# A change to a kernel

A Trainium2 kernel in raw Bass. Each change is traced through the code before it is run; then its result is given, and at the end why.

## The inputs

From the reference program:

~~~python
kernel_name = 'mk_metaformer_d1_conv_nhwc256_r2_9c6d52'
~~~

The reference program's inputs, by name, type and shape:

~~~text
x: float32 [1, 256, 64, 128]
L0_conv_protein_pair: float32 [1, 256, 256, 64]
L0_conv_compound_pair: float32 [1, 64, 64, 64]
L0_conv_z_mask: float32 [1, 256, 64, 1]
L0_conv_ln_w: float32 [128]
L0_conv_ln_b: float32 [128]
L0_conv_lnc_w: float32 [64]
L0_conv_lnc_b: float32 [64]
L0_conv_gate_w: float32 [128, 64]
L0_conv_gate_b: float32 [64]
L0_conv_lin_w: float32 [128, 64]
L0_conv_lin_b: float32 [64]
L0_conv_eg_w: float32 [128, 128]
L0_conv_eg_b: float32 [128]
L0_conv_as_w: float32 [64, 128]
L0_conv_as_b: float32 [128]
L0_ffn_Wr: float32 [128, 8]
L0_ffn_br: float32 [8]
L0_ffn_ln_g: float32 [8, 128]
L0_ffn_ln_b: float32 [8, 128]
L0_ffn_W1: float32 [8, 128, 512]
L0_ffn_b1: float32 [8, 512]
L0_ffn_W2: float32 [8, 512, 128]
L0_ffn_b2: float32 [8, 128]
~~~

## The kernel

This version passes the check below. Parts that the changes do not touch are left out, as marked.

~~~python
import numpy as np
import concourse.bass as bass
from concourse import mybir
from contextlib import ExitStack
f32 = mybir.dt.float32
bf16 = mybir.dt.bfloat16
ALU = mybir.AluOpType
ACT = mybir.ActivationFunctionType
AX = mybir.AxisListType
P = 128
NP, NC, E, C = 256, 64, 128, 64
IC = NP // P
TG = 4
GROUPS = IC * NC // TG
# ... lines 15 to 31 stand in the diff
BATCHES = ((0, 0, NC), (1, 0, SPLIT), (1, SPLIT, NC))
AHEAD = 7
BIG = 3.0e38
f16 = mybir.dt.float16
i32 = mybir.dt.int32
u32 = mybir.dt.uint32
def pipeline(eng, count, unroll, stages, depth=2, before=None, after=None):
    longest = max(max(lag) if isinstance(lag, tuple) else lag for lag, _ in stages)
    peel = -(-(longest + depth) // unroll)
    def step(n, u, top):
        for lag, stage in stages:
            if isinstance(lag, tuple):
                at_work = [not isinstance(n, int) or 0 <= n - l < top for l in lag]
                if any(at_work):
                    stage(n, u, at_work)
                continue
            if isinstance(n, int) and not 0 <= n - lag < top:
                continue
            stage(n - lag, (u - lag) % unroll)
    for n in range(peel * unroll):
        if before and n % unroll == 0:
            before(n)
        step(n, n % unroll, count)
    if after:
        assert after[0] >= count - 1
    with eng.Fori(peel, count // unroll) as t:
        if before:
            before(t * unroll)
        for u in range(unroll):
            step(t * unroll + u, u, count)
    if after and after[0] == count - 1:
        after[1]()
    for n in range(count, count + longest):
        if before and n % unroll == 0:
            before(n)
# ... lines 67 to 72 stand in the diff
            eng.wait_ge(sem, base)
# ... lines 74 to 80 stand in the diff
        def sem(name):
            return ctx.enter_context(nc.semaphore(name))
        PPb = sb("PPb", [P, P, IC * C])
# ... lines 84 to 88 left out
        rows = sb("rows", [P, NC, ROW])
        xr = rows[:, :, :].rearrange("p j r -> p (j r)")[:, 0:8 * TG * E].rearrange("p (s t e) -> p s t e", s=8, t=TG)
        work = sb("work", [P, 5632])
# ... lines 92 to 116 left out
        ones3 = sb("ones3", [3, P], bf16)
        ident = sb("ident", [P, P])
        K8 = sb("K8", [P, NE])
# ... lines 120 to 122 left out
        brow = ABTf[0:1, 1024:1408].bitcast(bf16).rearrange("p (r n) -> p r n", r=3)
        brow2 = ABTf[0:1, 1408:1792].bitcast(bf16).rearrange("p (r n) -> p r n", r=3)
# ... lines 125 to 162 stand in the diff
        W1s = flat[:, 8192:12288].rearrange("p (e h) -> p e h", e=NE)
        W2s = flat[:, 12288:16384].rearrange("p (e k d) -> p e k d", e=NE, k=HC)
        b1r = CPz[0:1, :, :].rearrange("p c j -> p (c j)")
# ... lines 166 to 190 stand in the diff
            "w_loaded v_setup p_setup t_setup b3_dma cp_loaded cp_done "
# ... lines 192 to 194 left out
            "x1T_psum x1T_copied x1_kept logit_psum logit_done "
# ... lines 196 to 202 stand in the diff
        g_loaded = [sem(f"g_loaded{u}") for u in range(4)]
        pp_loaded = [sem(f"pp_loaded{u}") for u in range(IC)]
# ... lines 205 to 212 stand in the diff
        block = ctx.enter_context(nc.Block())
        x3 = x.rearrange("o (p h) j e -> (o h) p j e", p=P)
        g4 = g_dram.rearrange("p (n q) -> p n q", n=GROUPS)
        NW = 17
        out_rows = out.rearrange("o i j e -> (o i j) e")
        @block.sync
        def _(sp):
# ... lines 220 to 235 left out
            def pp_piece(h, n):
                sp.dma_start(PPb[:, bass.ds(n * 8, 8), :], ppv[:, h, bass.ds(n * 8, 8), :]).then_inc(pp_loaded[h], 16)
            xg = x3.rearrange("h p (n t) e -> h p n (t e)", t=TG)
            cpv = cp.rearrange("o j k c -> k (o j) c")
            def load_x(n, u):
                wait_reuse(sp, s.x_norm, n, 8)
                wait_reuse(sp, s.x_norm2, n, 8)
                sp.dma_start(xr[:, u, :, :].rearrange("p t e -> p (t e)"),
                             xg[bass.ds(n // GH, 1), :, bass.ds(n % GH, 1), :].rearrange("h p n q -> p (h n q)")).then_inc(x_loaded[u], 16)
                if u % 2:
                    pp_piece(0, n // 2)
                if u % 4 == 0:
                    for q in range(2):
# ... lines 249 to 255 stand in the diff
                        sp.wait_ge(g_stored[v], 16 * (GROUPS // 4))
                else:
                    sp.wait_ge(s.tail_done, 1)
                sp.wait_ge(s.blk_done, 8 * (h + 1))
                def load_gates(n, u):
                    wait_reuse(sp, s.x1_kept, n, 4, GH * h)
                    wait_reuse(sp, s.x1T_psum, n, 4, GH * h)
                    sp.dma_start(gr[:, u, :, :].rearrange("p t e -> p (t e)"),
                                 g4[:, bass.ds(n + GH * h, 1), :].rearrange("p a q -> p (a q)")).then_inc(g_loaded[u], 16)
                    sp.dma_start(xk[:, u, :, :].rearrange("p t e -> p (t e)"),
                                 xg[h:h + 1, :, bass.ds(n, 1), :].rearrange("h p n q -> p (h n q)")).then_inc(g_loaded[u], 16)
# ... lines 267 to 270 left out
            sp.dma_start(W1s, W1.rearrange("e d h -> d e h")).then_inc(fw_loaded, 16)
            sp.dma_start(W2s, W2.rearrange("e (k p) d -> p e k d", p=P)).then_inc(fw_loaded, 16)
            sp.dma_start(b1r, b1.rearrange("(o e) d -> o (e d)", o=1)).then_inc(fw_loaded, 16)
# ... lines 274 to 311 stand in the diff
            pool.memset(meanw[:, :], 1.0 / P).then_inc(s.p_setup, 1)
            pool.memset(run[:, :], 0.0).then_inc(s.p_setup, 1)
            pool.wait_ge(s.p_setup, 11)
            pool.affine_select(out=ident[:, :], in_=ident[:, :], compare_op=ALU.not_equal, fill=1.0,
                               base=0, pattern=[[-1, P]], channel_multiplier=1).then_inc(s.p_setup, 1)
            pool.tensor_copy(K8[:, :], K8i).then_inc(s.p_setup, 1)
            pool.tensor_copy(IG[:, :], IGi[:, :]).then_inc(s.p_setup, 1)
            pool.tensor_copy(tau[:, :], taui[:, :]).then_inc(s.p_setup, 1)
            pool.affine_select(out=tri[:, :], in_=tri[:, :], compare_op=ALU.is_ge, fill=0.0,
                               base=-1, pattern=[[1, P]], channel_multiplier=-1).then_inc(s.p_setup, 1)
# ... lines 322 to 335 left out
            for h in range(IC):
# ... lines 337 to 362 left out
                else:
# ... lines 364 to 368 left out
                    for i in range(STEPS):
# ... lines 370 to 374 left out
                        if i >= GH:
# ... lines 376 to 405 stand in the diff
            for r in range(3):
                act.dma_start(zb3[r:r + 1, :], brow[:, r, :]).then_inc(s.b3_dma, 16)
                act.dma_start(ab3[r:r + 1, :], brow2[:, r, :]).then_inc(s.b3_dma, 16)
            def norm_x(n, u):
# ... lines 410 to 412 left out
                for t in (2, 3):
                    i = act.activation(zh[:, g, t, :], xr[:, u, t, :], ACT.Identity, bias=shift[:, w, g, t - 2:t - 1],
                                       scale=rs2[:, w, g * TG + t:g * TG + t + 1])
# ... lines 416 to 439 left out
            for h in range(IC):
# ... lines 441 to 475 left out
                def weights(b):
                    _, j0, j1 = BATCHES[b]
# ... lines 478 to 485 left out
                if h:
# ... lines 487 to 492 left out
                    act.activation(gbT, ps[7][:, 0:2 * NE], ACT.Copy).then_inc(s.gb_kept, 1)
                    act.wait_ge(s.gb_kept, 1)
                    for e in range(NE):
                        a = act.activation(Am[:, e, :], ident[:, :], ACT.Identity, bias=gbT[:, NE + e:NE + e + 1], scale=gbT[:, e:e + 1])
                    a.then_inc(s.am_done, 1)
                weights(2 * h)
# ... lines 499 to 516 stand in the diff
            dve.memset(asz[:, :, :], 0.0).then_inc(s.v_setup, 1)
# ... lines 518 to 526 left out
            dve.tensor_tensor(rowv[:, 3, 0:E], ps[1][0:1, 0:E], rowv[:, 1, 0:E], ALU.add).then_inc(s.v_setup, 1)
# ... lines 528 to 589 left out
            dve.wait_ge(s.p_setup, 16)
            dve.tensor_scalar(gbM[:, 0:NE], ident[0:2 * NE, 0:NE], SCALE, None, ALU.mult)
            dve.tensor_tensor(gbM[:, NE:], ident[0:2 * NE, NE:2 * NE], ident[0:2 * NE, 0:NE], ALU.subtract).then_inc(s.gbM_step, 1)
            dve.wait_ge(s.gbM_step, 1)
# ... lines 594 to 600 stand in the diff
            def choose(b):
                h, j0, j1 = BATCHES[b]
                nj, c = j1 - j0, choices[b]
                tails = [TAIL * b]
                def tail(i):
                    i.then_inc(s.tail, 1)
                    tails[0] += 1
                    dve.wait_ge(s.tail, tails[0])
                over = lambda a, shape: a.rearrange("p (t o) -> p t o", o=1).broadcast_to(shape)
# ... lines 610 to 617 left out
                for r in range(2):
# ... lines 619 to 622 left out
                    if r == 0:
                        tail(dve.tensor_tensor(c.oh, k8, bc(c.m12[:, S1, :]), ALU.is_equal))
                        tail(dve.scalar_tensor_tensor(L[:, j0:j1, :], c.oh, -BIG, L[:, j0:j1, :], ALU.mult, ALU.add))
                dve.tensor_tensor(c.m12[:, DL, :], c.m12[:, M2, :], c.m12[:, M1, :], ALU.subtract)
# ... lines 627 to 641 stand in the diff
                tail(dve.tensor_copy(tot[:, :], c.rank[:, :, nj - 1:nj].rearrange("p g o -> p (g o)")))
                dve.tensor_scalar(c.base, IG[:, :], float(CAP), -1.0, ALU.mult, ALU.add)
                sh, dv = (rows[:, j0:j1, q:q + 1].rearrange("p j o -> p (j o)") for q in (SH, RS))
                tail(dve.tensor_tensor(sh, sh, dv, ALU.mult))
                dve.tensor_tensor(c.base, c.base, run[:, :], ALU.add)
# ... lines 647 to 662 stand in the diff
                dve.tensor_scalar(rows[:, j0:j1, WLO:WHI + 1], rows[:, j0:j1, WLO:WHI + 1], 1.0 / SCALE, None, ALU.mult).then_inc(s.tail_done, 1)
            for h in range(IC):
                dve.wait_ge(s.blk_copied, 8 * h + 8)
                g0 = GH * h
# ... lines 667 to 702 left out
                def deviations(i, u, at_work):
# ... lines 704 to 707 left out
                    if at_work[1]:
                        at = bass.ds((i - X1LAG - 1) * TG, TG)
# ... lines 710 to 720 left out
                def gate_b(n, u4):
                    dve.wait_ge(s.as_done, n + (1 + g0))
# ... lines 723 to 725 left out
                    dve.wait_ge(s.as_mul, n + (1 + g0))
                    dve.tensor_tensor(gr[:, u4, :, :], gr[:, u4, :, :], xk[:, u4, :, :], ALU.add).then_inc(s.x1_done, 1)
# ... lines 728 to 731 left out
            def step(i):
# ... lines 733 to 770 stand in the diff
                i = dve.scalar_tensor_tensor(W2h[:, e, 1, :, :], W2s[:, e, :, :], SCALE, W2h[:, e, 0, :, :], ALU.mult, ALU.subtract)
# ... lines 772 to 776 left out
            for r in range(3):
                fstep(dve.tensor_copy(b2p[:, r, :], b2s))
# ... lines 779 to 812 stand in the diff
            pe.wait_ge(s.p_setup, 16)
# ... lines 814 to 832 left out
                i.then_inc(s.proj_done, 1)
# ... lines 834 to 842 stand in the diff
                        pe.wait_ge(s.blk_done, 8 * h)
# ... lines 844 to 873 left out
                g0 = GH * h
# ... lines 875 to 895 left out
                def logit(n, u):
                    pe.wait_ge(s.x1T_copied, n + (1 + g0))
                    wait_reuse(pe, s.logit_done, n, 1, g0)
# ... lines 899 to 906 left out
                    pe.wait_ge(s.gb_kept, 1)
# ... lines 908 to 915 stand in the diff
                if e >= 4:
                    pe.wait_ge(s.f_step, 2 + e - 4)
                pe.matmul(ps[e % 4][:, :], Am[:, e, :], W1s[:, e, :], start=True, stop=False)
                pe.matmul(ps[e % 4][:, :], mean16, b1r[:, e * H:(e + 1) * H], start=False, stop=True).then_inc(s.ft_setup, 1)
# ... lines 920 to 972 stand in the diff
    nc = bacc.Bacc("TRN2", target_bir_lowering=False, num_devices=1)
    arrays, args = {}, []
    for name in INS:
# ... lines 976 to 987 stand in the diff
    + ["L0_ffn_" + n for n in "Wr br ln_g ln_b W1 b1 W2 b2".split()]
~~~

## The check

Each version is built for the chip and then run in the instruction-level simulator with its race detector on. The run must end, and the outputs must be finite and agree with the reference within bounds. A version can fail by a data race, a semaphore race, a deadlock, NaN or inf, wrong values, a read of memory that it has not written, or a refusal by the build. The simulator fills memory that was never written with NaN and refuses most reads of bytes that still belong to an earlier tile. The race detector takes semaphore waits and drains, with what follows from them, as order. Queue order serves between TensorE's matmuls and transposes, except in the row-tile case below; on another engine it does not order a compute instruction's write after an earlier compute instruction's read, whatever the distance. It also counts as data races, when nothing orders them, two engines on one PSUM bank and 32-partition quadrant, reads included; two matmuls from different row tiles of one tiling mode into one bank and quadrant; and two Pool instructions in which different Q7 cores both read or both write the same 16 partitions, the cores being counted from each operand's start partition. A wait on an engine's compute instruction covers its earlier compute instructions. Most reads of SBUF or PSUM bytes last written under another tensor's name are refused, padding included.

## Change 1, to the kernel above

~~~diff
--- before.py
+++ after.py
@@ -15,17 +15,19 @@
 GH = GROUPS // IC
 NE, D, H = 8, 128, 512
 HC = H // P
-NPAIR = NE * (NE - 1) // 2
 N = NP * NC
-RB = 2
-TR = RB * P
-CAP = N + TR
-CT = CAP // TR
-RING = 4
-TILES = -(-((N + NPAIR * (TR - 1)) // TR) // RING) * RING
+LISTS = 2
+NG = LISTS * NE
+CAP = N + P
+CT = CAP // P
+HALVES = 2
+RING = 6
+CUT = -(-((N + (NE - 1) * (P - 1)) // P) // HALVES)
+TILES = LISTS * CUT
 SCALE = 16.0
 ROW = D + 8
-R1, RS, SH, WLO, WHI, TOK = range(D, D + 6)
+ROW2 = ROW + D
+R1, RS, SH, WLO, WHI, TOK, POS = range(D, D + 7)
 X1LAG = 4
 STEPS = GH + X1LAG
 SPLIT = 28
@@ -67,6 +69,30 @@
         step(n, n % unroll, count)
         if after and after[0] == n:
             after[1]()
+def two_lists(eng, stages, depth, before=None):
+    longest = max(lag for lag, _ in stages)
+    def step(n, u):
+        for lag, stage in stages:
+            if isinstance(n, int) and not 0 <= n - lag < TILES:
+                continue
+            stage(n - lag, (u - lag) % RING, int(n - lag >= CUT) if isinstance(n, int) else now[0])
+    def single(n0, n1):
+        for n in range(n0, n1):
+            if before and n % RING == 0:
+                before(n)
+            step(n, n % RING)
+    now = [0]
+    at = 0
+    for now[0], start, end in ((0, longest + depth, CUT), (1, CUT + longest, TILES)):
+        first, last = -(-start // RING), end // RING
+        single(at, first * RING)
+        with eng.Fori(first, last) as t:
+            if before:
+                before(t * RING)
+            for u in range(RING):
+                step(t * RING + u, u)
+        at = last * RING
+    single(at, TILES + longest)
 def wait_reuse(eng, sem, n, depth, base=0):
     if isinstance(n, int) and n < depth:
         if base:
@@ -74,7 +100,7 @@
         return
     eng.wait_ge(sem, n + (base - depth + 1))
 def build(nc, x, pp, cp, z_mask, ln_w, ln_b, lnc_w, lnc_b, gate_w, gate_b, lin_w, lin_b, eg_w, eg_b,
-          as_w, as_b, Wr, br, ffn_g, ffn_b, W1, b1, W2, b2, pairs, out, g_dram, row_dram):
+          as_w, as_b, Wr, br, ffn_g, ffn_b, W1, b1, W2, b2, out, g_dram, row_dram, row2_dram):
     with ExitStack() as ctx:
         def sb(name, shape, dt=f32):
             return ctx.enter_context(nc.sbuf_tensor(name, shape, dt))
@@ -125,38 +151,42 @@
         Wraw = ABTf[:, 1792:2048]
         xk = ABTf[:, 0:2048].rearrange("p (s t e) -> p s t e", s=4, t=TG)
         L = work[:, 3072:3584].rearrange("p (j e) -> p j e", e=NE)
-        M1, M2, S1, S2, DL, LT, PA, PB, PT, PID = range(10)
+        M1, M2, S1, S2, DL, LT, PA, PB, PT, PU = range(10)
         idx = sb("idx", [P, NC], u32)
-        tot = sb("tot", [P, NPAIR], bf16)
-        run = sb("run", [P, NPAIR])
-        IG = sb("IG", [P, NPAIR])
-        IGi = work[:, 5568:5568 + NPAIR].bitcast(i32)
-        pairT = sb("pairT", [P, 2, NPAIR])
+        tot = sb("tot", [P, NG], bf16)
+        run = sb("run", [P, NG])
+        IG = sb("IG", [P, NG])
+        IGi = work[:, 5568:5568 + NG].bitcast(i32)
         tri = sb("tri", [P, P], bf16)
         allone = sb("allone", [P, P], bf16)
         meanw = sb("meanw", [P, P])
-        pad = work[:, 1536:1536 + RB * ROW].rearrange("p (b r) -> p b r", b=RB)
+        pad = work[:, 2048:2048 + ROW2]
         tokid = sb("tokid", [P, IC, NC], i32)
-        tau = sb("tau", [P, 1])
-        taui = work[:, 5608:5609].bitcast(i32)
-        nti = work[:, 0:2 * NPAIR].bitcast(i32).rearrange("p (v g) -> p v g", v=2)
-        ntf = work[:, 64:64 + 8 * NPAIR].rearrange("p (v g) -> p v g", v=8)
-        Q = work[:, 320:328]
+        tau = sb("tau", [P, HALVES])
+        taui = work[:, 5608:5608 + HALVES].bitcast(i32)
+        nti = work[:, 0:2 * NG].bitcast(i32).rearrange("p (v g) -> p v g", v=2)
+        ntf = work[:, 64:64 + 3 * NG].rearrange("p (v g) -> p v g", v=3)
+        below = work[:, 128:128 + HALVES * NG].rearrange("p (b g) -> p b g", b=HALVES)
+        ends_below = work[:, 192:192 + HALVES * NG].rearrange("p (b g) -> p b g", b=HALVES)
+        NQ = HALVES * LISTS
+        group, passed, Q = work[:, 256:256 + NQ], work[:, 264:264 + NQ], work[:, 272:272 + 2 * NQ]
         gbM = sb("gbM", [2 * NE, 2 * NE])
-        TAIL, FSTEPS = 27, 15
-        first_row = work[0:1, 512:512 + P].bitcast(i32)
-        experts = work[0:1, 768:768 + 2 * P + 4].bitcast(i32).rearrange("p (n v) -> p n v", v=2)
+        TAIL, FSTEPS = 25, 15
+        first_row = work[0:1, 1024:1024 + HALVES * TILES].bitcast(i32).rearrange("p (n b) -> p n b", b=HALVES)
+        EFRONT = 3
+        EROWS = TILES + EFRONT + RING
+        experts = work[0:1, 1408:1408 + HALVES * EROWS].bitcast(i32).rearrange("p (n b) -> p n b", b=HALVES)
         class Choice:
             def __init__(self, space, nj, eqs, oh, rank, ohp, keep, m12, base):
                 def take(start, size):
                     return space[:, start:start + size]
                 self.eqs = take(eqs, NE * nj).rearrange("p (j e) -> p j e", e=NE)
                 self.oh = take(oh, NE * nj).rearrange("p (j e) -> p j e", e=NE)
-                self.rank = take(rank, NPAIR * nj).rearrange("p (g j) -> p g j", g=NPAIR)
-                self.ohp = take(ohp, NPAIR * nj // 2).bitcast(bf16).rearrange("p (g j) -> p g j", g=NPAIR)
-                self.keep = take(keep, NPAIR * nj // 2).bitcast(bf16).rearrange("p (g j) -> p g j", g=NPAIR)
+                self.rank = take(rank, NG * nj).rearrange("p (g j) -> p g j", g=NG)
+                self.ohp = take(ohp, NG * nj // 2).bitcast(bf16).rearrange("p (g j) -> p g j", g=NG)
+                self.keep = take(keep, NG * nj // 2).bitcast(bf16).rearrange("p (g j) -> p g j", g=NG)
                 self.m12 = take(m12, 10 * nj).rearrange("p (v j) -> p v j", v=10)
-                self.base = take(base, NPAIR)
+                self.base = take(base, NG)
         flat = PPb[:, :, :].rearrange("p a b -> p (a b)")
         W1h = flat[:, 0:4096].bitcast(f16).rearrange("p (e r h) -> p e r h", e=NE, r=2)
         W2h = flat[:, 4096:8192].bitcast(f16).rearrange("p (e r k d) -> p e r k d", e=NE, r=2, k=HC)
@@ -166,25 +196,22 @@
         ABf = AB[:, :, :, :].rearrange("p h c j -> p (h c j)")
         b2s = ABf[0:1, 0:NE * D]
         b2p = ABf[0:1, 1024:2560].bitcast(bf16).rearrange("p (r n) -> p r n", r=3)
-        b23 = ABf[0:3, 2560:3072].bitcast(bf16)
-        nk = NPAIR * SPLIT // 2
+        b23 = ABf[:, 2560:3072].bitcast(bf16)
+        nk = NG * SPLIT // 2
         at = 4480 + 2 * NE * SPLIT
         choices = [Choice(work, NC, 0, 512, 1024, 2816, 3712, 4608, 5376),
                    Choice(ABf, SPLIT, 4480, 4480 + NE * SPLIT, at, at + 2 * nk, at + 3 * nk, at + 4 * nk, at + 4 * nk + 10 * SPLIT),
                    Choice(work, NC - SPLIT, 0, 512, 1024, 2816, 3712, 4608, 5376)]
-        at += 4 * nk + 10 * SPLIT + NPAIR
-        choices[2].keep = ABf[:, at:at + NPAIR * (NC - SPLIT) // 2].bitcast(bf16).rearrange("p (g j) -> p g j", g=NPAIR)
+        at += 4 * nk + 10 * SPLIT + NG
+        choices[2].keep = ABf[:, at:at + NG * (NC - SPLIT) // 2].bitcast(bf16).rearrange("p (g j) -> p g j", g=NG)
         gbn = ABf[0:2 * NE, 3072:3200]
         gbT = ABf[:, 3200:3216]
         Am = ABf[:, 3328:4352].rearrange("p (e m) -> p e m", e=NE)
-        Hf = ABf[:, 0:2 * RB * H].rearrange("p (e q h) -> p e q h", e=2, q=2)
-        Hp = ABf[:, 4096:8192].bitcast(f16).rearrange("p (s r k t) -> p s r k t", s=4, r=2, k=HC)
+        Hf = ABf[:, 0:2 * H].rearrange("p (b h) -> p b h", b=HALVES)
+        Hp = ABf[:, 4608:6656].bitcast(f16).rearrange("p (s r h) -> p s r h", s=4, r=2)
         Bf = B[:, :, :].rearrange("p j c -> p (j c)")
-        Rw = Bf[:, 0:RING * RB * ROW].rearrange("p (s b r) -> p s b r", s=RING, b=RB)
-        xn = Bf[:, 1088:2112].rearrange("p (s b d) -> p s b d", s=RING, b=RB)
-        xTp = Bf[:, 2112:2624].bitcast(f16).rearrange("p (s r t) -> p s r t", s=2, r=2)
-        acc = Bf[:, 2624:3648].rearrange("p (s b d) -> p s b d", s=RING, b=RB)
-        token = Bf[:, 3648:3656].bitcast(u32).rearrange("p (s b) -> p s b", s=RING)
+        Rw = Bf[:, 0:RING * HALVES * ROW2].rearrange("p (s b r) -> p s b r", s=RING, b=HALVES)
+        xTp = Bf[:, 3200:3712].bitcast(f16).rearrange("p (s r t) -> p s r t", s=2, r=2)
         mean16 = ABf[0:1, 4352:4480]
         ps = [ctx.enter_context(nc.psum_tensor(f"ps{i}", [P, 512], f32)) for i in range(8)]
         S = {n: sem(n) for n in (
@@ -196,7 +223,7 @@
             "rs_kept tail w_given rank_psum keep_set tail_done "
             "table Q_done tbl_psum cnt_done tbl_done pads_out pad_set "
             "gbM_step f_step ft_setup gb_kept am_done w1_high w2_high b3f_dma "
-            "store_next token_kept xn_scaled xn_done xT_psum xT_hi xT_lo y_first y_done".split())}
+            "b23_zero xn_done xT_psum xT_hi xT_lo".split())}
         s = type("S", (), S)
         x_loaded = [sem(f"x_loaded{u}") for u in range(8)]
         g_stored = [sem(f"g_stored{u}") for u in range(4)]
@@ -205,8 +232,8 @@
         moved = [sem(f"moved{u}") for u in range(4)]
         scattered = sem("scattered")
         fw_loaded = sem("fw_loaded")
-        h_psum, h_done = ([sem(f"{name}{q}") for q in range(4)] for name in ("h_psum", "h_done"))
-        h_high, h_parts, y_psum = ([sem(f"{name}{e}") for e in range(2)] for name in ("h_high", "h_parts", "y_psum"))
+        h_psum, h_full, h_parts, y_psum, y_done = ([sem(f"{name}{b}") for b in range(HALVES)]
+                                                   for name in ("h_psum", "h_full", "h_parts", "y_psum", "y_done"))
         r_loaded = [sem(f"r_loaded{u}") for u in range(RING)]
         o_stored = [sem(f"o_stored{u}") for u in range(RING)]
         HB = (2, 3, 6, 7)
@@ -249,7 +276,6 @@
                         sp.dma_start(CPraw[q * C:(q + 1) * C, bass.ds(n * 2, 8), :],
                                      cpv[:, bass.ds(n * 2, 8), :]).then_inc(s.cp_loaded, 16)
             pipeline(sp, GROUPS, 8, [(0, load_x)], depth=8)
-            sp.dma_start(pairT[:, :, :], pairs.rearrange("(o r) g -> o r g", o=1).broadcast_to([P, 2, NPAIR])).then_inc(s.cp_loaded, 16)
             for h in range(IC):
                 if h == 0:
                     for v in range(4):
@@ -274,38 +300,44 @@
             sp.dma_start(gbn[0:NE, :], ffn_g).then_inc(fw_loaded, 16)
             sp.dma_start(gbn[NE:, :], ffn_b).then_inc(fw_loaded, 16)
             sp.dma_start(b2s, b2.rearrange("(o e) d -> o (e d)", o=1)).then_inc(fw_loaded, 16)
-            sp.wait_ge(s.pad_set, 3)
-            sp.dma_start(row_dram[NPAIR * CAP:NPAIR * CAP + TR, :].rearrange("(p b) r -> p b r", b=RB), pad).then_inc(s.pads_out, 16)
+            sp.wait_ge(s.pad_set, 2)
+            sp.dma_start(row_dram[NE * CAP:NE * CAP + P, :], pad[:, 0:ROW]).then_inc(s.pads_out, 16)
+            sp.dma_start(row2_dram[NE * CAP:NE * CAP + P, :], pad).then_inc(s.pads_out, 16)
             sp.wait_ge(s.cnt_done, 1)
-            with sp.Fori(0, NPAIR // 4) as quad:
-                _, counts = nc.values_load_multi_w_load_instructions(nti[0:1, 1, bass.ds(quad * 4, 4)], [mybir.EngineType.SP],
-                                                                     min_val=0, max_val=N)
-                for k in range(4):
-                    sp.dma_start(row_dram[bass.ds((quad * 4 + k) * CAP + counts[k], TR), :].rearrange("(p b) r -> p b r", b=RB),
-                                 pad).then_inc(s.pads_out, 16)
+            for table, width, g0 in ((row_dram, ROW, 0), (row2_dram, ROW2, NE)):
+                for q in range(0, NE, 4):
+                    _, counts = nc.values_load_multi_w_load_instructions(nti[0:1, 1, g0 + q:g0 + q + 4], [mybir.EngineType.SP],
+                                                                         min_val=0, max_val=N)
+                    for k in range(4):
+                        sp.dma_start(table[bass.ds(counts[k] + (q + k) * CAP, P), :], pad[:, 0:width]).then_inc(s.pads_out, 16)
             sp.wait_ge(s.f_step, FSTEPS)
+            sp.wait_ge(s.b23_zero, 1)
             for r in range(3):
                 sp.dma_start(b23[r:r + 1, :], b2p[:, r, :]).then_inc(s.b3f_dma, 16)
             sp.wait_ge(s.tbl_done, 1)
             for u in range(4):
                 sp.wait_ge(moved[u], 16 * NC // 4)
             sp.wait_ge(scattered, 16 * NC)
-            sp.wait_ge(s.pads_out, 16 * (NPAIR + 1))
-            def load_tile(n, u):
+            sp.wait_ge(s.pads_out, 16 * (NG + 2))
+            def load_tile(n, u, second):
                 if not isinstance(n, int) or n >= RING:
-                    sp.wait_ge(s.y_done, n - (RING - 1))
-                first = sp.value_load(first_row[:, bass.ds(n, 1)], min_val=0, max_val=NPAIR * CT)
-                sp.dma_start(Rw[:, u, :, :].rearrange("p b r -> p (b r)"),
-                             row_dram[bass.ds(first * TR, TR), :].rearrange("(p b) r -> p (b r)", b=RB)).then_inc(r_loaded[u], 16)
-            pipeline(sp, TILES, RING, [(0, load_tile)], depth=RING)
+                    sp.wait_ge(o_stored[u], (n // RING) * (16 * HALVES))
+                if isinstance(n, int) and n == CUT:
+                    for v in range(RING):
+                        sp.wait_ge(o_stored[v], 16 * HALVES * len(range(v, CUT, RING)))
+                table, width = (row2_dram, ROW2) if second else (row_dram, ROW)
+                for b in range(HALVES):
+                    first = sp.value_load(first_row[:, bass.ds(n, 1), b], min_val=0, max_val=NE * CT)
+                    sp.dma_start(Rw[:, u, b, 0:width], table[bass.ds(first * P, P), :]).then_inc(r_loaded[u], 16)
+            two_lists(sp, [(0, load_tile)], RING)
         @block.gpsimd
         def _(pool):
             pool.memset(half[:, :], -0.5).then_inc(s.p_setup, 1)
             pool.memset(ident[:, :], 0.0).then_inc(s.p_setup, 1)
             pool.memset(ones3[:, :], 1.0).then_inc(s.p_setup, 1)
             pool.iota(K8i[:, :], pattern=[[-1, NE]], base=NE, channel_multiplier=0).then_inc(s.p_setup, 1)
-            pool.iota(IGi[:, :], pattern=[[1, NPAIR]], base=0, channel_multiplier=0).then_inc(s.p_setup, 1)
-            pool.iota(taui[:, :], pattern=[[0, 1]], base=0, channel_multiplier=1).then_inc(s.p_setup, 1)
+            pool.iota(IGi[:, :], pattern=[[0, LISTS], [1, NE]], base=0, channel_multiplier=0).then_inc(s.p_setup, 1)
+            pool.iota(taui[:, :], pattern=[[1, HALVES]], base=0, channel_multiplier=HALVES).then_inc(s.p_setup, 1)
             pool.iota(tokid[:, :, :], pattern=[[NC, IC], [1, NC]], base=0, channel_multiplier=IC * NC).then_inc(s.p_setup, 1)
             pool.memset(tri[:, :], 1.0).then_inc(s.p_setup, 1)
             pool.memset(allone[:, :], 1.0).then_inc(s.p_setup, 1)
@@ -376,30 +408,23 @@
                             scatter(TG * (i - GH), TG * (i - GH + 1))
                     scatter(TG * X1LAG, SPLIT)
                     pool.wait_ge(s.tail_done, 3)
-                    pool.memset(pad[:, :, 0:TOK], 0.0).then_inc(s.pad_set, 1)
-                    pool.memset(pad[:, :, TOK + 1:], 0.0).then_inc(s.pad_set, 1)
-                    pool.memset(pad[:, :, TOK:TOK + 1].bitcast(i32), 1 << 20).then_inc(s.pad_set, 1)
+                    pool.memset(pad[:, :], 0.0).then_inc(s.pad_set, 1)
+                    pool.wait_ge(s.pad_set, 1)
+                    pool.memset(pad[:, TOK:POS + 1].bitcast(i32), 1 << 20).then_inc(s.pad_set, 1)
                     scatter(SPLIT, NC)
             last_token = pool.to_reg(N - 1)
-            def norm_tile(n, u):
-                pool.wait_ge(r_loaded[u], (n // RING) * 16 + 16)
-                wait_reuse(pool, s.xT_psum, n, RING)
-                pool.tensor_tensor(xn[:, u, :, :], Rw[:, u, :, 0:D], Rw[:, u, :, RS:RS + 1].broadcast_to([P, RB, D]), ALU.mult).then_inc(s.xn_scaled, 1)
-                if not isinstance(n, int) or n >= RING:
-                    pool.wait_ge(o_stored[u], (n // RING) * 16 * RB)
-                pool.wait_ge(s.xn_scaled, n + 1)
-                pool.tensor_tensor(xn[:, u, :, :], xn[:, u, :, :], Rw[:, u, :, SH:SH + 1].broadcast_to([P, RB, D]), ALU.add).then_inc(s.xn_done, 1)
-                pool.tensor_copy(token[:, u, :], Rw[:, u, :, TOK:TOK + 1].rearrange("p b o -> p (b o)").bitcast(u32)).then_inc(s.token_kept, 1)
-            def store_tile(n, u):
-                pool.wait_ge(s.token_kept, n + 1)
-                pool.wait_ge(s.y_done, n + 1)
-                pool.sem_inc(s.store_next, 1)
-                for b in range(RB):
-                    pool.indirect_dma_start(out_rows, bass.IndirectOffsetOnAxis(ap=token[:, u, b:b + 1], axis=0),
-                                            acc[:, u, b, :], None, bounds_check=last_token, oob_is_err=False).then_inc(o_stored[u], 16)
-            pipeline(pool, TILES, RING, [(0, norm_tile), (3, store_tile)], depth=RING)
+            last_row = pool.to_reg(NE * CAP - 1)
+            def store_tile(n, u, second):
+                for b in range(HALVES):
+                    pool.wait_ge(y_done[b], n + 1)
+                    at = TOK if second else POS
+                    pool.indirect_dma_start(out_rows if second else row2_dram,
+                                            bass.IndirectOffsetOnAxis(ap=Rw[:, u, b, at:at + 1].bitcast(u32), axis=0),
+                                            Rw[:, u, b, 0:D] if second else Rw[:, u, b, :], None,
+                                            bounds_check=last_token if second else last_row, oob_is_err=False).then_inc(o_stored[u], 16)
+            two_lists(pool, [(3, store_tile)], 1)
             for u in range(RING):
-                pool.wait_ge(o_stored[u], 16 * RB * (TILES // RING))
+                pool.wait_ge(o_stored[u], 16 * HALVES * len(range(u, TILES, RING)))
         @block.scalar
         def _(act):
             act.wait_ge(s.v_setup, 12)
@@ -499,18 +524,21 @@
             for e in range(NE):
                 act.wait_ge(s.ft_setup, e + 2)
                 act.activation(W1h[:, e, 0, :], ps[e % 4][:, :], ACT.Copy).then_inc(s.w1_high, 1)
-            def xT_high(n, u):
+            def xT_high(n, u, second):
                 act.wait_ge(s.xT_psum, n + 1)
                 if not isinstance(n, int) or n >= 2:
-                    act.wait_ge(h_psum[3], n - 1)
-                act.activation(xTp[:, u % 2, 0, :], ps[u % 2][:, 0:TR], ACT.Copy).then_inc(s.xT_hi, 1)
-            def gelus(n, u, e):
-                for q in range(2):
-                    act.wait_ge(h_psum[2 * e + q], n + 1)
-                    if not isinstance(n, int) or n >= 1:
-                        act.wait_ge(h_parts[e], n)
-                    act.activation(Hf[:, e, q, :], ps[HB[2 * e + q]][:, :], ACT.Gelu, scale=1.0 / SCALE).then_inc(h_done[2 * e + q], 1)
-            pipeline(act, TILES, RING, [(0, xT_high), (1, lambda n, u: gelus(n, u, 0)), (1, lambda n, u: gelus(n, u, 1))])
+                    act.wait_ge(h_psum[1], n - 1)
+                act.activation(xTp[:, u % 2, 0, :], ps[u % 2][:, 0:HALVES * P], ACT.Copy).then_inc(s.xT_hi, 1)
+            def gelus(n, u, b):
+                hs = 2 * (u % 2) + b
+                act.wait_ge(h_psum[b], n + 1)
+                if not isinstance(n, int) or n >= 2:
+                    act.wait_ge(y_psum[b], n - 1)
+                act.activation(Hp[:, hs, 0, :], ps[HB[hs]][:, :], ACT.Gelu, scale=1.0 / SCALE)
+                if not isinstance(n, int) or n >= 1:
+                    act.wait_ge(h_parts[b], n)
+                act.activation(Hf[:, b, :], ps[HB[hs]][:, :], ACT.Gelu, scale=1.0 / SCALE).then_inc(h_full[b], 1)
+            two_lists(act, [(1, xT_high), (2, lambda n, u, second: gelus(n, u, 0)), (2, lambda n, u, second: gelus(n, u, 1))], 2)
         @block.vector
         def _(dve):
             dve.memset(CPz[:, :, :], 0.0).then_inc(s.v_setup, 1)
@@ -594,7 +622,7 @@
             dve.tensor_scalar(gbM[:, NE:], gbM[:, NE:], SCALE / D, None, ALU.mult).then_inc(s.gbM_step, 1)
             pipeline(dve, GROUPS // 2, 4, [(0, stat_x), (1, norm_x), (3, lambda q, v: ab_x(q * 2 + 1, 1)),
                                               (1, lambda q, v: norm_group(q, v, 1)), (2, lambda q, v: ab_x(q * 2, 0))])
-            dve.wait_ge(s.cp_loaded, 16 * (2 * GROUPS // 4 + 1))
+            dve.wait_ge(s.cp_loaded, 16 * (2 * GROUPS // 4))
             for q in range(2):
                 lo, hi = q * C, (q + 1) * C
                 dve.tensor_copy(CPz[lo:hi, q::2, :], CPraw[lo:hi, :, q::2].rearrange("k j c -> k c j")).then_inc(s.cp_done, 1)
@@ -627,15 +655,14 @@
                 dve.tensor_tensor(c.m12[:, PA, :], c.m12[:, S1, :], c.m12[:, S2, :], ALU.max)
                 dve.tensor_tensor(c.m12[:, PB, :], c.m12[:, S1, :], c.m12[:, S2, :], ALU.min)
                 tail(dve.tensor_tensor(c.m12[:, LT, :], c.m12[:, S1, :], c.m12[:, S2, :], ALU.is_gt))
-                dve.tensor_scalar(c.m12[:, PT, :], c.m12[:, PA, :], -0.5, 1.5, ALU.mult, ALU.add)
                 tail(dve.tensor_scalar(c.m12[:, LT, :], c.m12[:, LT, :], -2.0, 1.0, ALU.mult, ALU.add))
-                dve.tensor_tensor(c.m12[:, PT, :], c.m12[:, PT, :], c.m12[:, PA, :], ALU.mult)
                 tail(dve.tensor_tensor(c.m12[:, DL, :], c.m12[:, DL, :], c.m12[:, LT, :], ALU.mult))
-                tail(dve.tensor_tensor(c.m12[:, PID, :], c.m12[:, PT, :], c.m12[:, PB, :], ALU.subtract))
-                tail(dve.tensor_scalar(c.m12[:, PID, :], c.m12[:, PID, :], float(NPAIR - 1), None, ALU.add))
-                gj = [P, NPAIR, nj]
-                tail(dve.tensor_tensor(c.ohp, c.m12[:, PID, :].rearrange("p (o j) -> p o j", o=1).broadcast_to(gj),
-                                       over(IG[:, :], gj), ALU.is_equal))
+                gj = [P, NG, nj]
+                ej = [P, NE, nj]
+                for r in range(LISTS):
+                    i = dve.tensor_tensor(c.ohp[:, r * NE:(r + 1) * NE, :], c.m12[:, PA + r, :].rearrange("p (o j) -> p o j", o=1).broadcast_to(ej),
+                                          over(K8[:, :], ej), ALU.is_equal)
+                tail(i)
                 dve.wait_ge(s.keep_set, 2 * b + 2)
                 fl = lambda a: a.rearrange("p g j -> p (g j)")
                 tail(dve.tensor_tensor_scan(fl(c.rank), fl(c.keep), fl(c.ohp), 0.0, ALU.mult, ALU.add))
@@ -647,16 +674,17 @@
                 tail(dve.tensor_scalar(sh, sh, -1.0, 1.0, ALU.mult, ALU.add))
                 dve.wait_ge(s.rank_psum, b + 1)
                 if h == 0:
-                    dve.memset(rows[:, :, TOK + 1:], 0.0)
+                    dve.memset(rows[:, :, POS + 1:], 0.0)
                 dve.tensor_copy(rows[:, j0:j1, TOK:TOK + 1].rearrange("p j o -> p (j o)").bitcast(i32), tokid[:, h, j0:j1])
-                dve.tensor_tensor(run[:, :], run[:, :], ps[7][:, 64:64 + NPAIR], ALU.add)
-                tail(dve.tensor_tensor(c.base, c.base, ps[7][:, 0:NPAIR], ALU.add))
+                dve.tensor_tensor(run[:, :], run[:, :], ps[7][:, 64:64 + NG], ALU.add)
+                tail(dve.tensor_tensor(c.base, c.base, ps[7][:, 0:NG], ALU.add))
                 tail(dve.tensor_tensor(c.rank, c.rank, over(c.base, gj), ALU.add))
                 tail(dve.tensor_tensor(c.rank, c.rank, c.ohp, ALU.mult))
-                tail(dve.tensor_reduce(c.m12[:, PT, :], c.rank.rearrange("p g j -> p j g"), AX.X, ALU.add))
+                tail(dve.tensor_reduce(c.m12[:, PT:PT + LISTS, :], c.rank.rearrange("p (l g) j -> p l j g", l=LISTS), AX.X, ALU.add))
                 if h:
                     for u in range(4):
                         dve.wait_ge(moved[u], 16 * NC // 4)
+                dve.tensor_copy(rows[:, j0:j1, POS:POS + 1].rearrange("p j o -> p (j o)").bitcast(i32), c.m12[:, PU, :])
                 tail(dve.tensor_copy(idx[:, j0:j1], c.m12[:, PT, :]))
                 assert tails[0] == TAIL * (b + 1), tails
                 dve.wait_ge(s.w_given, b + 1)
@@ -733,38 +761,41 @@
                 i.then_inc(s.table, 1)
                 steps[0] += 1
                 dve.wait_ge(s.table, steps[0])
-            NT_, ENDS, ONES, CMP, TMP, OHG, T2 = range(7)
+            NT_, ENDS, ONES = range(3)
             dve.tensor_copy(nti[:, 1, :], run[:, :]).then_inc(s.cnt_done, 1)
             dve.memset(ntf[:, ONES, :], 1.0)
-            step(dve.tensor_scalar(ntf[:, NT_, :], run[:, :], float(TR - 1), None, ALU.add))
+            step(dve.tensor_scalar(ntf[:, NT_, :], run[:, :], float(P - 1), None, ALU.add))
+            dve.memset(ntf[:, ONES, NE:NE + 1], 0.0)
             step(dve.tensor_copy(nti[:, 0, :], ntf[:, NT_, :]))
-            step(dve.tensor_scalar(nti[:, 0, :], nti[:, 0, :], TR.bit_length() - 1, None, ALU.arith_shift_right))
+            step(dve.tensor_scalar(nti[:, 0, :], nti[:, 0, :], P.bit_length() - 1, None, ALU.arith_shift_right))
             step(dve.tensor_copy(ntf[:, NT_, :], nti[:, 0, :]))
             step(dve.tensor_tensor_scan(ntf[:, ENDS, :], ntf[:, ONES, :], ntf[:, NT_, :], 0.0, ALU.mult, ALU.add))
-            q = lambda k: Q[:, k:k + 1]
-            step(dve.tensor_scalar(ntf[:, CMP, :], ntf[:, ENDS, :], tau[:, :], None, ALU.is_le))
-            step(dve.tensor_tensor(ntf[:, TMP, :], ntf[:, CMP, :], ntf[:, ENDS, :], ALU.mult))
-            dve.tensor_reduce(q(3), ntf[:, CMP, :], AX.X, ALU.add)
-            step(dve.tensor_reduce(q(4), ntf[:, TMP, :], AX.X, ALU.max))
-            dve.tensor_scalar(ntf[:, OHG, :], IG[:, :], q(3), None, ALU.is_equal)
-            step(dve.tensor_scalar(q(0), q(3), float(CT), None, ALU.mult))
-            dve.tensor_tensor(ntf[:, TMP, :], ntf[:, OHG, :], pairT[:, 0, :], ALU.mult)
-            dve.tensor_tensor(ntf[:, T2, :], ntf[:, OHG, :], pairT[:, 1, :], ALU.mult)
-            step(dve.tensor_tensor(q(0), q(0), tau[:, :], ALU.add))
-            dve.tensor_reduce(q(1), ntf[:, TMP, :], AX.X, ALU.add)
-            dve.tensor_reduce(q(2), ntf[:, T2, :], AX.X, ALU.add)
-            step(dve.tensor_tensor(q(0), q(0), q(4), ALU.subtract))
-            step(dve.tensor_scalar(q(0), q(0), float(NPAIR * CT), None, ALU.min))
+            bg = [P, HALVES, NG]
+            ends = ntf[:, ENDS, :].rearrange("p (o g) -> p o g", o=1).broadcast_to(bg)
+            bl = lambda a: a.rearrange("p (b l) -> p b l", b=HALVES)
+            taus = tau[:, :].rearrange("p (b o) -> p b o", o=1).broadcast_to([P, HALVES, LISTS])
+            step(dve.tensor_tensor(below, ends, tau[:, :].rearrange("p (b o) -> p b o", o=1).broadcast_to(bg), ALU.is_le))
+            step(dve.tensor_tensor(ends_below, below, ends, ALU.mult))
+            dve.tensor_reduce(group, below.rearrange("p b (l g) -> p (b l) g", l=LISTS), AX.X, ALU.add)
+            step(dve.tensor_reduce(passed, ends_below.rearrange("p b (l g) -> p (b l) g", l=LISTS), AX.X, ALU.max))
+            dve.tensor_scalar(Q[:, NQ:], group, float(NE - 1), None, ALU.min)
+            dve.tensor_tensor(bl(passed), taus, bl(passed), ALU.subtract)
+            step(dve.tensor_scalar(Q[:, 0:NQ], group, float(CT), None, ALU.mult))
+            step(dve.tensor_tensor(Q[:, 0:NQ], Q[:, 0:NQ], passed, ALU.add))
+            step(dve.tensor_scalar(Q[:, 0:NQ], Q[:, 0:NQ], float(NE * CT), None, ALU.min))
             dve.sem_inc(s.Q_done, 1)
+            dve.memset(experts[:, :, :], 0)
             dve.wait_ge(s.tbl_psum, 1)
-            dve.memset(experts[:, 0:2, :], 0)
-            dve.tensor_copy(first_row, ps[6][0:1, 0:P])
-            dve.tensor_copy(experts[:, 2:, :], ps[6][0:1, P:3 * P].rearrange("p (v n) -> p n v", v=2)).then_inc(s.tbl_done, 1)
+            for v, (table, at) in enumerate(((first_row, 0), (experts, EFRONT))):
+                i = dve.tensor_copy(table[:, at:at + TILES, :].rearrange("p (l t) b -> p l t b", l=LISTS),
+                                    ps[6 + v][0:1, :].rearrange("p (b l t) -> p l t b", b=HALVES, l=LISTS)[:, :, 0:CUT, :])
+            i.then_inc(s.tbl_done, 1)
             fs = [0]
             def fstep(i):
                 i.then_inc(s.f_step, 1)
                 fs[0] += 1
                 dve.wait_ge(s.f_step, fs[0])
+            dve.memset(ABf[:, 2560:3072], 0.0).then_inc(s.b23_zero, 1)
             dve.wait_ge(fw_loaded, 16 * 6)
             dve.wait_ge(s.w2_high, 1)
             for e in range(NE):
@@ -779,34 +810,27 @@
                 if r < 2:
                     fstep(dve.tensor_tensor(b2s, b2s, b2p[:, r, :], ALU.subtract))
             assert fs[0] == FSTEPS, fs
-            def xT_low(n, u):
+            def norm(n, u, second):
+                if second:
+                    return
+                dve.wait_ge(r_loaded[u], (n // RING) * (16 * HALVES) + 16 * HALVES)
+                for b in range(HALVES):
+                    i = dve.tensor_scalar(Rw[:, u, b, ROW:ROW2], Rw[:, u, b, 0:D], Rw[:, u, b, RS:RS + 1], Rw[:, u, b, SH:SH + 1], ALU.mult, ALU.add)
+                i.then_inc(s.xn_done, 1)
+            def xT_low(n, u, second):
                 dve.wait_ge(s.xT_hi, n + 1)
-                dve.tensor_tensor(xTp[:, u % 2, 1, :], ps[u % 2][:, 0:TR], xTp[:, u % 2, 0, :], ALU.subtract).then_inc(s.xT_lo, 1)
-            def split(n, u, e):
-                hs = (2 * u + e) % 4
-                high, low = (Hp[:, hs, r, :, :].rearrange("p k t -> p (k t)") for r in range(2))
-                full = Hf[:, e, :, :].rearrange("p q h -> p (q h)")
-                dve.wait_ge(h_done[2 * e + 1], n + 1)
-                if not isinstance(n, int) or n >= 2:
-                    dve.wait_ge(y_psum[e], n - 1)
-                dve.tensor_copy(high, full).then_inc(h_high[e], 1)
-                dve.wait_ge(h_high[e], n + 1)
-                dve.tensor_tensor(low, full, high, ALU.subtract).then_inc(h_parts[e], 1)
-            def mix(n, u, e):
-                dve.wait_ge(y_psum[e], n + 1)
-                if e == 0:
-                    if not isinstance(n, int) or n >= RING:
-                        dve.wait_ge(o_stored[u], (n // RING) * 16 * RB)
-                else:
-                    dve.wait_ge(s.y_first, n + 1)
-                for b in range(RB):
-                    i = dve.scalar_tensor_tensor(acc[:, u, b, :], ps[4 + e][:, b * D:(b + 1) * D], Rw[:, u, b, WLO + e:WLO + e + 1],
-                                                 Rw[:, u, b, 0:D] if e == 0 else acc[:, u, b, :], ALU.mult, ALU.add)
-                i.then_inc(s.y_done if e else s.y_first, 1)
-            def part(f, e):
-                return lambda n, u: f(n, u, e)
-            pipeline(dve, TILES, RING, [(0, xT_low), (1, part(split, 0)), (2, part(mix, 0)),
-                                     (1, part(split, 1)), (2, part(mix, 1))], depth=4)
+                dve.tensor_tensor(xTp[:, u % 2, 1, :], ps[u % 2][:, 0:HALVES * P], xTp[:, u % 2, 0, :], ALU.subtract).then_inc(s.xT_lo, 1)
+            def h_low(n, u, b):
+                hs = 2 * (u % 2) + b
+                dve.wait_ge(h_full[b], n + 1)
+                dve.tensor_tensor(Hp[:, hs, 1, :], Hf[:, b, :], Hp[:, hs, 0, :], ALU.subtract).then_inc(h_parts[b], 1)
+            def mix(n, u, second, b):
+                dve.wait_ge(y_psum[b], n + 1)
+                w = WHI if second else WLO
+                dve.scalar_tensor_tensor(Rw[:, u, b, 0:D], ps[4 + b][:, 0:D], Rw[:, u, b, w:w + 1], Rw[:, u, b, 0:D],
+                                         ALU.mult, ALU.add).then_inc(y_done[b], 1)
+            two_lists(dve, [(0, norm), (1, xT_low), (2, lambda n, u, second: h_low(n, u, 0)), (3, lambda n, u, second: mix(n, u, second, 0)),
+                            (2, lambda n, u, second: h_low(n, u, 1)), (3, lambda n, u, second: mix(n, u, second, 1))], 2)
         @block.tensor
         def _(pe):
             pe.wait_ge(s.w_loaded, 16 * NW)
@@ -834,9 +858,9 @@
             pipeline(pe, GROUPS, 4, [(0, zT_x), (1, proj)])
             pe.wait_ge(s.abm_done, GROUPS)
             def ranks(b):
-                pe.wait_ge(s.tail, TAIL * b + 20)
-                pe.matmul(ps[7][:, 0:NPAIR], tri[:, :], tot[:, :], start=True, stop=True)
-                pe.matmul(ps[7][:, 64:64 + NPAIR], allone[:, :], tot[:, :], start=True, stop=True).then_inc(s.rank_psum, 1)
+                pe.wait_ge(s.tail, TAIL * b + 18)
+                pe.matmul(ps[7][:, 0:NG], tri[:, :], tot[:, :], start=True, stop=True)
+                pe.matmul(ps[7][:, 64:64 + NG], allone[:, :], tot[:, :], start=True, stop=True).then_inc(s.rank_psum, 1)
             for h in range(IC):
                 for m in range(C // 2 // 4):
                     if h:
@@ -908,8 +932,8 @@
                 if h:
                     ranks(2)
             pe.wait_ge(s.Q_done, 1)
-            for k in range(3):
-                i = pe.matmul(ps[6][0:1, k * P:(k + 1) * P], Q[:, k:k + 1], ident[:, :], start=True, stop=True)
+            for k in range(2 * NQ):
+                i = pe.matmul(ps[6 + k // NQ][0:1, k % NQ * P:(k % NQ + 1) * P], Q[:, k:k + 1], ident[:, :], start=True, stop=True)
             i.then_inc(s.tbl_psum, 1)
             pe.wait_ge(s.am_done, 1)
             for e in range(NE):
@@ -920,53 +944,54 @@
             pe.wait_ge(s.f_step, FSTEPS)
             pe.wait_ge(s.b3f_dma, 48)
             pe.wait_ge(s.tbl_done, 1)
-            def xT(n, u):
-                pe.wait_ge(s.xn_done, n + 1)
-                wait_reuse(pe, s.xT_lo, n, 2)
-                for b in range(RB):
-                    i = pe.transpose(ps[u % 2][:, b * P:(b + 1) * P], xn[:, u, b, :], ident[:, :])
+            def xT(n, u, second):
+                if second:
+                    pe.wait_ge(r_loaded[u], (n // RING) * (16 * HALVES) + 16 * HALVES)
+                else:
+                    pe.wait_ge(s.xn_done, n + 1)
+                if not isinstance(n, int) or n >= 2:
+                    pe.wait_ge(s.xT_lo, n - 1)
+                for b in range(HALVES):
+                    i = pe.transpose(ps[u % 2][:, b * P:(b + 1) * P], Rw[:, u, b, ROW:ROW2], ident[:, :])
                 i.then_inc(s.xT_psum, 1)
             chosen = []
             def load_experts(n):
                 _, chosen[:] = nc.values_load_multi_w_load_instructions(
-                    experts[:, bass.ds(n, RING + 2), :].rearrange("p n v -> p (n v)"), [mybir.EngineType.PE],
+                    experts[:, bass.ds(n, RING + 1), :].rearrange("p n b -> p (n b)"), [mybir.EngineType.PE],
                     min_val=0, max_val=NE - 1,
-                    skip_runtime_bounds_check_because="each is an expert of the pairs' table, or the zero before them")
-            def up(n, u, e):
-                x_ = chosen[((u + 1) % RING + 1) * 2 + e]
+                    skip_runtime_bounds_check_because="each is an expert of the table, or the zero beside them")
+            def up(n, u, b):
+                hs = 2 * (u % 2) + b
+                x_ = chosen[((u + 2) % RING + 1) * HALVES + b]
                 pe.wait_ge(s.xT_lo, n + 1)
+                if not isinstance(n, int) or n >= 2:
+                    pe.wait_ge(h_full[b], n - 1)
                 w = lambda r, k: W1h[:, bass.ds(x_, 1), r, k * P:(k + 1) * P].rearrange("p a m -> p (a m)")
+                xt = lambda r: xTp[:, u % 2, r, b * P:(b + 1) * P]
                 for k in range(HC):
-                    q = 2 * e + k // 2
-                    if k % 2 == 0 and (not isinstance(n, int) or n >= 1):
-                        pe.wait_ge(h_done[q], n)
-                    o = ps[HB[q]][:, k % 2 * TR:(k % 2 + 1) * TR]
-                    pe.matmul(o, w(0, k), xTp[:, u % 2, 0, :], start=True, stop=False)
-                    pe.matmul(o, w(0, k), xTp[:, u % 2, 1, :], start=False, stop=False)
-                    i = pe.matmul(o, w(1, k), xTp[:, u % 2, 0, :], start=False, stop=True)
-                    if k % 2:
-                        i.then_inc(h_psum[q], 1)
-            def down(n, u, e):
-                hs = (2 * u + e) % 4
-                x_ = chosen[(u + 2) % RING * 2 + e]
-                pe.wait_ge(h_parts[e], n + 1)
+                    o = ps[HB[hs]][:, k * P:(k + 1) * P]
+                    pe.matmul(o, w(0, k), xt(0), start=True, stop=False)
+                    pe.matmul(o, w(0, k), xt(1), start=False, stop=False)
+                    i = pe.matmul(o, w(1, k), xt(0), start=False, stop=True)
+                i.then_inc(h_psum[b], 1)
+            def down(n, u, b):
+                hs = 2 * (u % 2) + b
+                x_ = chosen[(u + 3) % RING * HALVES + b]
+                pe.wait_ge(h_parts[b], n + 1)
                 if not isinstance(n, int) or n >= 1:
-                    pe.wait_ge(s.y_first if e == 0 else s.y_done, n)
-                o = lambda b: ps[4 + e][:, b * D:(b + 1) * D]
+                    pe.wait_ge(y_done[b], n)
+                o = ps[4 + b][:, 0:D]
                 w = lambda r, k: W2h[:, bass.ds(x_, 1), r, k, :].rearrange("p a d -> p (a d)")
-                hk = lambda r, k, b: Hp[:, hs, r, k, b * P:(b + 1) * P]
-                pe.matmul(ps[4 + e][:, 0:RB * D], ones3[:, :],
-                          b23[:, bass.ds(x_ * D, D)].rearrange("p (b d) -> p b d", b=1).broadcast_to([3, RB, D]), start=True, stop=False)
+                hk = lambda r, k: Hp[:, hs, r, k * P:(k + 1) * P]
+                pe.matmul(o, allone[:, :], b23[:, bass.ds(x_ * D, D)], start=True, stop=False)
                 for k in range(HC):
-                    for b in range(RB):
-                        pe.matmul(o(b), hk(0, k, b), w(0, k), start=False, stop=False)
-                        pe.matmul(o(b), hk(1, k, b), w(0, k), start=False, stop=False)
-                    for b in range(RB):
-                        i = pe.matmul(o(b), hk(0, k, b), w(1, k), start=False, stop=(k == HC - 1 and b == RB - 1))
-                i.then_inc(y_psum[e], 1)
-            def part(f, e):
-                return lambda n, u: f(n, u, e)
-            pipeline(pe, TILES, RING, [(0, xT), (1, part(up, 0)), (2, part(down, 0)), (1, part(up, 1)), (2, part(down, 1))], before=load_experts)
+                    pe.matmul(o, hk(0, k), w(0, k), start=False, stop=False)
+                    pe.matmul(o, hk(1, k), w(0, k), start=False, stop=False)
+                    i = pe.matmul(o, hk(0, k), w(1, k), start=False, stop=(k == HC - 1))
+                i.then_inc(y_psum[b], 1)
+            def part(f, b):
+                return lambda n, u, second: f(n, u, b)
+            two_lists(pe, [(1, xT), (2, part(up, 0)), (3, part(down, 0)), (2, part(up, 1)), (3, part(down, 1))], 2, before=load_experts)
 def kernel(**inputs):
     import concourse.bacc as bacc
     from concourse.bass_utils import run_bass_kernel_spmd as run
@@ -976,12 +1001,11 @@
         a = np.ascontiguousarray(inputs[name])
         arrays["in_" + name] = a
         args.append(nc.dram_tensor("in_" + name, a.shape, f32, kind="ExternalInput").ap())
-    arrays["pairs"] = np.array([(a, b) for a in range(NE) for b in range(a + 1, NE)], np.float32).T.copy()
-    args.append(nc.dram_tensor("pairs", (2, NPAIR), f32, kind="ExternalInput").ap())
     out = nc.dram_tensor("out", (1, NP, NC, E), f32, kind="ExternalOutput").ap()
     g_dram = nc.dram_tensor("g_dram", (P, IC * NC * E), f32, kind="Internal").ap()
-    row_dram = nc.dram_tensor("row_dram", (NPAIR * CAP + TR, ROW), f32, kind="Internal").ap()
-    build(nc, *args, out, g_dram, row_dram)
+    row_dram = nc.dram_tensor("row_dram", (NE * CAP + P, ROW), f32, kind="Internal").ap()
+    row2_dram = nc.dram_tensor("row2_dram", (NE * CAP + P, ROW2), f32, kind="Internal").ap()
+    build(nc, *args, out, g_dram, row_dram, row2_dram)
     r = run(nc, [arrays], core_ids=[0])
     return r.results[0]["out"]
 INS = ["x"] + ["L0_conv_" + n for n in "protein_pair compound_pair z_mask ln_w ln_b lnc_w lnc_b gate_w gate_b lin_w lin_b eg_w eg_b as_w as_b".split()] \
~~~

### Trace

1. Hunks in order.
   - Constants: pairs (28 groups) become two lists of 8 experts (NG=16). RING=6. ROW2=264 and POS=134 are new.
   - `two_lists` is a new loop driver.
   - Aliases of `work`, `ABf` and `Bf` change: pad, tables, Hp, Rw, xTp.
   - Semaphores: `y_done`, `h_full` and `h_parts` are per half; `b23_zero` is new.
   - SP: pads go to two tables, and `load_tile` has a wait at CUT.
   - Pool: iotas, pad memsets, `store_tile`.
   - ACT: `xT_high`, `gelus`.
   - DVE: `choose`, block tables, `norm`, `xT_low`, `h_low`, `mix`.
   - PE: `ranks`, table matmuls into ps[6] and ps[7], `xT`, `up`, `down`.
   - Host: `row2_dram` added, `pairs` removed.

2. Constants. N=16384. (16384+7*127)//128 = 17273//128 = 134, so CUT=67 and TILES=134. CAP=16512, CT=129. The exact ceiling here is 134 blocks too: list 0 never holds expert 7 and list 1 never expert 0, so a list's padding sum is a multiple of 128 and at most 889.

3. Tail counts. Two `tail` calls on PID go away and the one on ohp remains, so 27 becomes 25 and the wait for `tot` goes from 20 to 18. Is PA complete before ohp reads it? Three tails stand between them, each waited on. POS is written before `tail(dve.tensor_copy(idx...))`, whose increment covers it. The counts are consistent.

4. Expert order. K8 holds 8-e, so PA (the maximum) names the lower expert and PB the higher. List 0 mixes with WLO and list 1 with WHI. `c.base` starts from IG*CAP-1 with IG repeating 0..7, and PT and PU receive the two positions. This agrees.

5. Space in `work`. nti is 0..32, ntf 64..112, below 128..160, ends_below 192..224, Q 272..280, first_row 1024..1292, experts 1408..1694, pad 2048..2312. These are disjoint. In `Bf`, Rw takes 6*2*264=3168 and xTp starts at 3200. Hp takes 4608..6656 of `ABf`, and Hf takes 0..1024. No overlap appears among these.

6. Block tables. The scan resets at column 8 by the zero in ONES. Tau is 2p+b, so tile t of list l, half b, stands at column t of segment b*2+l, which is what the `(b l t)` view reads. Trailing blocks clamp to 8*129=1032, and row 1032*128=NE*CAP is the pad block. Its POS and TOK are 1<<20, past both bounds. Values close.

7. Table writes. `dve.memset(experts[:, :, :], 0)` now covers bytes that the later `tensor_copy` into experts rows 3..136 also writes. Is the pair ordered? The only wait between is `tbl_psum`, and PE's chain starts at `sem_inc(s.Q_done)`, issued before the memset. No semaphore orders the two writes on DVE; a copy to first_row stands between. The stated rule speaks of a write after an earlier read on one engine, and the Trainium skill does not say how the detector treats two such writes. This stays open as a possible B.

8. Expert registers. `before` loads rows n..n+6. `down`, lag 3, uses (u'+3)%6 = u; `up`, lag 2, uses u+1. The last load at n=132 ends at row 138, below EROWS=143. Symbolic `n // RING` now divides by 6 rather than 4; the printed lines do not show whether an expression permits this.

9. Reuse within the FFN, middle tile n.
   - `up` waits `h_full[b]` at n-1, freeing the bank that tile n-2 used.
   - `gelus` waits `y_psum[b]` at n-1 for Hp and `h_parts[b]` at n for Hf.
   - `down` waits `y_done[b]` at n for bank 4+b.
   - `xT` waits `xT_lo` at n-1, and DVE waits `xT_hi` before reading the same bank after ACT.
   
   Each shared PSUM bank and operand has its wait.

10. First trips. SP loads tiles 0..5 freely. DVE norms tile 0 on `r_loaded[0]`>=32. PE transposes tile 0 at its step 1. ACT, DVE and PE follow. Pool stores tile 0 after `y_done[b]`>=1. Tile 6 waits `o_stored[0]`>=32. Nothing blocks in the first list.

11. The driver at the list boundary. For PE, longest=3 and depth=2: steps 0..5 are single, the Fori covers 6..65, and single steps run from 66 to 71, then Fori(12,22). Is the pipeline emptied between the lists? `step` filters only by `0 <= n - lag < TILES`; there is no drain of stages at CUT. Tile 67 therefore enters at its usual step while tiles 64..66 are still in flight. The same holds on DVE and ACT.

12. SP at tile 67. It lies in single(66, 72), so `n == CUT` holds and SP waits `o_stored[v]` >= 32*len(range(v, 67, 6)) for each v. For v=0 that range is 0,6,...,66, twelve tiles, so 384. The value is reached only once tile 66 has been stored. The load of tile 67, and its increment of `r_loaded[1]`, come after this.

13. Who stores tile 66? Pool waits `y_done[b]`>=67, which is DVE's `mix(66)`. That needs `y_psum` of PE's `down(66)` at PE step 69, and before it `up(66)` at PE step 68.

14. PE step 68 in stage order: `xT` has lag 1, so `xT(67)` is issued first. Being in the second list it waits `r_loaded[1]` >= 11*32+32 = 384. Only SP's load of tile 67 gives the last 32. `up(66)`, `down(65)` and all later PE work stand behind this wait in the same queue.

15. Does some other order release it? SP's load of 67 needs tile 66's store; the store needs `mix(66)`; that needs PE's `up(66)`, behind `xT(67)`; `xT(67)` needs the load of 67. The cycle is closed without timing. DVE closes another: `xT_low(67)` at step 68 waits `xT_hi`>=68, ahead of `mix(66)` at step 69. Tile 65 is also stuck, its `down` being at PE step 68 after `xT(67)`. The lag cannot be absorbed by the six slots, since SP's wait asks for every store of list 0.

16. Weighing. The cycle at tile 67 is certain on every schedule. The unordered pair of DVE writes to experts would come earlier, but it is uncertain that it counts as a race; the division by 6 and the iota shape are unknown behaviour of the builder. The forecast is a deadlock at the boundary of the two lists.

Verdict before the run: it deadlocks (chance of passing: 4 in 100).

### Result

The version failed with a data race.

~~~text
RaceCondition: Single-core race (core 0)
WRITE(work) without proper synchronization with prior op WRITE(work) which is DVE instruction #1340, but this WRITE is only synchronized with DVE instructions through #1339.
Prior Instruction I-7133 : DVE Memset out=[dt.int32@work_set+1408:[[5632, 1], [1, 286]]] mode=Const constant=0 
Current Instruction I-7136 : DVE TensorCopy out=[dt.int32@work_set+1414:[[5632, 1], [1, 268]]] in=[dt.float32@ps7_set:[[512, 1], [128, 2], [1, 67], [256, 2]]]  update:S[tbl_done]++1
~~~

## Trying a fix

Step 7 left this pair open: the memset of `experts` (1408, 286 words) and the copy at 1414 (268 words), synchronized only through #1339. The repair makes DVE wait on that memset. Steps 11 to 15's cycle is hidden behind it; each list must drain at CUT.

~~~diff
--- before.py
+++ after.py
@@ -74,7 +74,7 @@
     def step(n, u):
         for lag, stage in stages:
-            if isinstance(n, int) and not 0 <= n - lag < TILES:
+            if isinstance(n, int) and not now[0] * CUT <= n - lag < (now[0] + 1) * CUT:
                 continue
-            stage(n - lag, (u - lag) % RING, int(n - lag >= CUT) if isinstance(n, int) else now[0])
+            stage(n - lag, (u - lag) % RING, now[0])
     def single(n0, n1):
         for n in range(n0, n1):
@@ -92,6 +92,6 @@
             for u in range(RING):
                 step(t * RING + u, u)
-        at = last * RING
-    single(at, TILES + longest)
+        single(last * RING, (now[0] + 1) * CUT + longest)
+        at = CUT
 def wait_reuse(eng, sem, n, depth, base=0):
     if isinstance(n, int) and n < depth:
@@ -785,5 +785,5 @@
             step(dve.tensor_scalar(Q[:, 0:NQ], Q[:, 0:NQ], float(NE * CT), None, ALU.min))
             dve.sem_inc(s.Q_done, 1)
-            dve.memset(experts[:, :, :], 0)
+            step(dve.memset(experts[:, :, :], 0))
             dve.wait_ge(s.tbl_psum, 1)
             for v, (table, at) in enumerate(((first_row, 0), (experts, EFRONT))):
~~~

The wait on `s.table` orders memset before copy. Every engine now finishes tiles 64 to 66 before entering tile 67, so SP's stores arrive. PE repeats steps 67 to 69, still under the experts loaded at 66, so rows stay tile + 3; the loops from 72 hold only list 1. Division by 6 in the loop waits and left-out uses of `s.table` remain risks, smaller than the two faults closed. Chance of passing: 80 in 100.

The patched version passed the check.

The run confirms that the build and check accept the patch; it was not run on a chip. It cures the race: DVE waits on the memset, issued after `Q_done`, so PE's table matmuls need not wait for it. No run tested the hunks in `two_lists` alone. They give up overlap of tiles 64 to 66 with 67, which SP's wait at CUT forbids anyway. The forecast's "SP's stores" are Pool's; SP waits for them.

## Why change 1 failed

The check's text decides the first case: on DVE, order between two writes comes from waits, drains and what follows from them. Before the change, `experts[:, 0:2, :]` was cleared and `experts[:, 2:, :]` copied, which are disjoint.

Harm on a chip is unclear. The Trainium skill's VectorE page measures stale same-engine reads after writes, removed by one intervening DVE op; here the `first_row` copy intervenes, but these are two writes.

The trace in hindsight. Step 7 found the exact pair and showed that no semaphore orders it, then left it open because the stated rule "speaks of a write after an earlier read". The check grants queue order between TensorE's matmuls and transposes, except in its row-tile case, and between compute instructions of another engine, such as these two on DVE, it counts waits and drains, with what follows from them. With the memset after `sem_inc(s.Q_done)`, that already decided the case.

Step 16 repeated the doubt and ranked the later fault first, although these writes come before any expert tile runs.

The cycle of steps 11 to 15 follows from the code, but the failing run stopped earlier, so no run showed it. The patched version does not have it: each engine issues the stages of list 0 through `single(last * RING, (now[0] + 1) * CUT + longest)` before any stage of list 1.

To carry over. When a write on an engine other than TensorE, such as this memset, is widened over bytes that a later write of the same engine fills, compare the two ranges. Then check that a drain stands between them, or a wait that follows from the completion of the first write or of a later compute instruction of that engine. An increment issued before the first write does not order it before the second.
